# Reordering of the TensorE stream in the relational-layer edge loop: the per-turn output product runs inside the following turn

A Trainium2 kernel in raw Bass, reviewed for correctness before it was run.

## The reference

~~~python
import numpy as np
import jax
import jax.numpy as jnp
def _softmax(x, axis=-1):
    return jax.nn.softmax(x, axis=axis)
def _gelu(x):
    return jax.nn.gelu(x, approximate=True)
def _silu(x):
    return jax.nn.silu(x)
def _sigmoid(x):
    return jax.nn.sigmoid(x)
def _layernorm(x, axis=-1, eps=1e-05):
    m = jnp.mean(x, axis=axis, keepdims=True)
    v = jnp.var(x, axis=axis, keepdims=True)
    return (x - m) / jnp.sqrt(v + eps)
def _scatter_add(tgt, idx, src, axis=0):
    return tgt.at[idx].add(src)
def _segment_sum(src, seg, n):
    return jax.ops.segment_sum(src, seg, n)
kernel_name = 'mk_gnn_preln_d4_gnn_r32_aec227'
def setup_inputs(seed: int=0):
    np.random.seed(seed)
    _w = jnp.asarray
    def _rec_inputs():
        import jax
        import jax.numpy as jnp
        _gk = jax.random.key(seed)
        x = -0.000202 + 1 * jax.random.normal(jax.random.fold_in(_gk, 1), (3125, 64), jnp.float32)
        _s = jax.random.randint(jax.random.fold_in(_gk, 2), (50000,), 0, 3125, jnp.int32)
        _d = jax.random.randint(jax.random.fold_in(_gk, 3), (50000,), 0, 3125, jnp.int32)
        _loop = jnp.arange(3125, dtype=jnp.int32)
        src = jnp.concatenate([_s, _d, _loop])
        dst = jnp.concatenate([_d, _s, _loop])
        _o = jnp.argsort(dst, stable=True)
        src = src[_o]
        dst = dst[_o]
        edge_attr_8 = 0.000254156 + 0.999948 * jax.random.normal(jax.random.fold_in(_gk, 12), (103125, 8), jnp.float32)
        edge_type_16 = jax.random.randint(jax.random.fold_in(_gk, 14), (103125,), 0, 16, jnp.int32)
        return (x, src, dst, edge_attr_8, edge_type_16)
    x, src, dst, edge_attr_8, edge_type_16 = _rec_inputs()
    def _L0_gnn_setup():
        import jax, jax.numpy as jnp
        import numpy as np
        N = 3125
        E = 50000
        DIN = 64
        DOUT = 64
        EPS = 1e-12
        def _sage_conv(x, src, dst, Wl, bl, Wr):
            agg = jax.ops.segment_sum(x[src], dst, num_segments=N)
            return agg @ Wl.T + bl + x @ Wr.T
        key = jax.random.key(seed)
        ks = jax.random.split(key, 10)
        x = jax.random.normal(ks[0], (N, DIN), dtype=jnp.float32)
        edge_index = jax.random.randint(ks[1], (2, E), 0, N, dtype=jnp.int32)
        edge_feature = jax.random.normal(ks[2], (E, 8), dtype=jnp.float32)
        s_in = 1.0 / np.sqrt(DIN)
        s_out = 1.0 / np.sqrt(DOUT)
        W1l = jax.random.uniform(ks[3], (DOUT, DIN), jnp.float32, -s_in, s_in)
        b1l = jax.random.uniform(ks[4], (DOUT,), jnp.float32, -s_in, s_in)
        W1r = jax.random.uniform(ks[5], (DOUT, DIN), jnp.float32, -s_in, s_in)
        W2l = jax.random.uniform(ks[6], (DOUT, DOUT), jnp.float32, -s_out, s_out)
        b2l = jax.random.uniform(ks[7], (DOUT,), jnp.float32, -s_out, s_out)
        W2r = jax.random.uniform(ks[8], (DOUT, DOUT), jnp.float32, -s_out, s_out)
        return {'x': x, 'edge_index': edge_index, 'edge_feature': edge_feature, 'W1l': W1l, 'b1l': b1l, 'W1r': W1r, 'W2l': W2l, 'b2l': b2l, 'W2r': W2r}
    _L0_gnn_all = _L0_gnn_setup()
    _L0_gnn_in = {k: v for k, v in _L0_gnn_all.items() if k in ('W1l', 'b1l', 'W1r', 'W2l', 'b2l', 'W2r')}
    del _L0_gnn_all
    def _L1_gnn_setup():
        import jax, jax.numpy as jnp
        import numpy as np
        N_NODES = 50000
        N_EDGES = 25000
        D_IN = 64
        D_OUT = 64
        NUM_RELS = 16
        key = jax.random.key(seed)
        k1, k2, k3, k4, k5 = jax.random.split(key, 5)
        feat = jax.random.normal(k1, (N_NODES, D_IN), dtype=jnp.float32)
        weight = jax.random.normal(k2, (NUM_RELS, D_IN, D_OUT), dtype=jnp.float32) * 0.05
        src = jax.random.randint(k3, (N_EDGES,), 0, N_NODES, dtype=jnp.int32)
        dst = jax.random.randint(k4, (N_EDGES,), 0, N_NODES, dtype=jnp.int32)
        etypes = jax.random.randint(k5, (N_EDGES,), 0, NUM_RELS, dtype=jnp.int32)
        return {'feat': feat, 'weight': weight, 'src': src, 'dst': dst, 'etypes': etypes}
    _L1_gnn_all = _L1_gnn_setup()
    _L1_gnn_in = {k: v for k, v in _L1_gnn_all.items() if k in ('weight',)}
    del _L1_gnn_all
    def _L2_gnn_setup():
        import jax, jax.numpy as jnp
        import numpy as np
        N_NODES = 50000
        N_EDGES = 25000
        D = 64
        NEG_SLOPE = 0.2
        def _gat_conv(x, src, dst, W, a_src, a_dst, b, n_nodes):
            h = x @ W
            alpha_s = h @ a_src
            alpha_d = h @ a_dst
            e = alpha_s[src] + alpha_d[dst]
            e = jnp.where(e > 0, e, NEG_SLOPE * e)
            m = jax.ops.segment_max(e, dst, num_segments=n_nodes)
            m = jnp.where(jnp.isfinite(m), m, 0.0)
            ex = jnp.exp(e - m[dst])
            s = jax.ops.segment_sum(ex, dst, num_segments=n_nodes)
            alpha = ex / (s[dst] + 1e-16)
            out = jax.ops.segment_sum(alpha[:, None] * h[src], dst, num_segments=n_nodes)
            return out + b
        def _add_self_loops(edge_index, n_nodes):
            loop = jnp.arange(n_nodes, dtype=edge_index.dtype)
            src = jnp.concatenate([edge_index[0], loop])
            dst = jnp.concatenate([edge_index[1], loop])
            return (src, dst)
        key = jax.random.key(seed)
        ks = jax.random.split(key, 16)
        x = jax.random.normal(ks[0], (N_NODES, D), dtype=jnp.float32)
        edge_index = jax.random.randint(ks[1], (2, N_EDGES), 0, N_NODES, dtype=jnp.int32)
        sc = 1.0 / np.sqrt(D)
        def lin(k):
            return jax.random.uniform(k, (D, D), jnp.float32, -sc, sc)
        def att(k):
            return jax.random.uniform(k, (D,), jnp.float32, -sc, sc)
        return {'x': x, 'edge_index': edge_index, 'W1': lin(ks[2]), 'a1s': att(ks[3]), 'a1d': att(ks[4]), 'b1': jnp.zeros((D,), jnp.float32), 'W2': lin(ks[5]), 'a2s': att(ks[6]), 'a2d': att(ks[7]), 'b2': jnp.zeros((D,), jnp.float32), 'W3': lin(ks[8]), 'a3s': att(ks[9]), 'a3d': att(ks[10]), 'b3': jnp.zeros((D,), jnp.float32)}
    _L2_gnn_all = _L2_gnn_setup()
    _L2_gnn_in = {k: v for k, v in _L2_gnn_all.items() if k in ('W1', 'a1s', 'a1d', 'b1', 'W2', 'a2s', 'a2d', 'b2', 'W3', 'a3s', 'a3d', 'b3')}
    del _L2_gnn_all
    def _L3_gnn_setup():
        import jax, jax.numpy as jnp
        import numpy as np
        N_NODES = 3125
        IN_DIM = 64
        HID = 64
        N_EDGES = 50000
        EPS = 1e-05
        SLOPE = 0.01
        def _glorot(key, shape):
            fan_in, fan_out = (shape[1], shape[0])
            lim = jnp.sqrt(6.0 / (fan_in + fan_out))
            return jax.random.uniform(key, shape, jnp.float32, -lim, lim)
        def _sage_mean(h, src, dst, W_self, W_neigh, b):
            msg_sum = jax.ops.segment_sum(h[src], dst, num_segments=N_NODES)
            deg = jax.ops.segment_sum(jnp.ones_like(dst, jnp.float32), dst, num_segments=N_NODES)
            h_neigh = msg_sum / jnp.maximum(deg, 1.0)[:, None]
            return h @ W_self.T + h_neigh @ W_neigh.T + b
        def _bn(h, gamma, beta):
            mu = jnp.mean(h, axis=0)
            var = jnp.mean(jnp.square(h - mu), axis=0)
            return (h - mu) * jax.lax.rsqrt(var + EPS) * gamma + beta
        key = jax.random.key(seed)
        ks = jax.random.split(key, 8)
        x = jax.random.normal(ks[0], (N_NODES, IN_DIM), jnp.float32)
        src = jax.random.randint(ks[1], (N_EDGES,), 0, N_NODES, jnp.int32)
        dst = jax.random.randint(ks[2], (N_EDGES,), 0, N_NODES, jnp.int32)
        edge_index = jnp.stack([src, dst])
        return {'x': x, 'edge_index': edge_index, 'W_self1': _glorot(ks[3], (HID, IN_DIM)), 'W_neigh1': _glorot(ks[4], (HID, IN_DIM)), 'b1': jnp.zeros((HID,), jnp.float32), 'gamma1': jnp.ones((HID,), jnp.float32), 'beta1': jnp.zeros((HID,), jnp.float32), 'W_self2': _glorot(ks[5], (HID, HID)), 'W_neigh2': _glorot(ks[6], (HID, HID)), 'b2': jnp.zeros((HID,), jnp.float32), 'gamma2': jnp.ones((HID,), jnp.float32), 'beta2': jnp.zeros((HID,), jnp.float32)}
    _L3_gnn_all = _L3_gnn_setup()
    _L3_gnn_in = {k: v for k, v in _L3_gnn_all.items() if k in ('W_self1', 'W_neigh1', 'b1', 'gamma1', 'beta1', 'W_self2', 'W_neigh2', 'b2', 'gamma2', 'beta2')}
    del _L3_gnn_all
    return {'x': x, 'src': src, 'dst': dst, 'edge_attr_8': edge_attr_8, 'edge_type_16': edge_type_16, 'L0_gnn_W1l': _L0_gnn_in['W1l'], 'L0_gnn_b1l': _L0_gnn_in['b1l'], 'L0_gnn_W1r': _L0_gnn_in['W1r'], 'L0_gnn_W2l': _L0_gnn_in['W2l'], 'L0_gnn_b2l': _L0_gnn_in['b2l'], 'L0_gnn_W2r': _L0_gnn_in['W2r'], 'L1_gnn_weight': _L1_gnn_in['weight'], 'L2_gnn_W1': _L2_gnn_in['W1'], 'L2_gnn_a1s': _L2_gnn_in['a1s'], 'L2_gnn_a1d': _L2_gnn_in['a1d'], 'L2_gnn_b1': _L2_gnn_in['b1'], 'L2_gnn_W2': _L2_gnn_in['W2'], 'L2_gnn_a2s': _L2_gnn_in['a2s'], 'L2_gnn_a2d': _L2_gnn_in['a2d'], 'L2_gnn_b2': _L2_gnn_in['b2'], 'L2_gnn_W3': _L2_gnn_in['W3'], 'L2_gnn_a3s': _L2_gnn_in['a3s'], 'L2_gnn_a3d': _L2_gnn_in['a3d'], 'L2_gnn_b3': _L2_gnn_in['b3'], 'L3_gnn_W_self1': _L3_gnn_in['W_self1'], 'L3_gnn_W_neigh1': _L3_gnn_in['W_neigh1'], 'L3_gnn_b1': _L3_gnn_in['b1'], 'L3_gnn_gamma1': _L3_gnn_in['gamma1'], 'L3_gnn_beta1': _L3_gnn_in['beta1'], 'L3_gnn_W_self2': _L3_gnn_in['W_self2'], 'L3_gnn_W_neigh2': _L3_gnn_in['W_neigh2'], 'L3_gnn_b2': _L3_gnn_in['b2'], 'L3_gnn_gamma2': _L3_gnn_in['gamma2'], 'L3_gnn_beta2': _L3_gnn_in['beta2']}
def reference(x, src, dst, edge_attr_8, edge_type_16, L0_gnn_W1l, L0_gnn_b1l, L0_gnn_W1r, L0_gnn_W2l, L0_gnn_b2l, L0_gnn_W2r, L1_gnn_weight, L2_gnn_W1, L2_gnn_a1s, L2_gnn_a1d, L2_gnn_b1, L2_gnn_W2, L2_gnn_a2s, L2_gnn_a2d, L2_gnn_b2, L2_gnn_W3, L2_gnn_a3s, L2_gnn_a3d, L2_gnn_b3, L3_gnn_W_self1, L3_gnn_W_neigh1, L3_gnn_b1, L3_gnn_gamma1, L3_gnn_beta1, L3_gnn_W_self2, L3_gnn_W_neigh2, L3_gnn_b2, L3_gnn_gamma2, L3_gnn_beta2):
    import jax
    import jax.numpy as jnp
    def _L0_gnn_ref(x, edge_index, edge_feature, W1l, b1l, W1r, W2l, b2l, W2r):
        import jax, jax.numpy as jnp
        import numpy as np
        N = 3125
        E = 50000
        DIN = 64
        DOUT = 64
        EPS = 1e-12
        def _sage_conv(x, src, dst, Wl, bl, Wr):
            agg = jax.ops.segment_sum(x[src], dst, num_segments=N)
            return agg @ Wl.T + bl + x @ Wr.T
        src, dst = (edge_index[0], edge_index[1])
        h = _sage_conv(x, src, dst, W1l, b1l, W1r)
        h = jax.nn.relu(h)
        nrm = jnp.linalg.norm(h, axis=-1, keepdims=True)
        h = h / jnp.maximum(nrm, EPS)
        out = _sage_conv(h, src, dst, W2l, b2l, W2r)
        return out
    def _L1_gnn_ref(feat, weight, src, dst, etypes):
        import jax, jax.numpy as jnp
        import numpy as np
        N_NODES = 50000
        N_EDGES = 25000
        D_IN = 64
        D_OUT = 64
        NUM_RELS = 16
        num_rels = weight.shape[0]
        h_src = feat[src]
        msg = jnp.zeros((h_src.shape[0], weight.shape[2]), dtype=feat.dtype)
        for r in range(num_rels):
            mask = etypes == r
            msg = msg + h_src * mask[:, None].astype(feat.dtype) @ weight[r]
        out = jax.ops.segment_sum(msg, dst, num_segments=feat.shape[0])
        return out
    def _L2_gnn_ref(x, edge_index, W1, a1s, a1d, b1, W2, a2s, a2d, b2, W3, a3s, a3d, b3):
        import jax, jax.numpy as jnp
        import numpy as np
        N_NODES = 50000
        N_EDGES = 25000
        D = 64
        NEG_SLOPE = 0.2
        def _gat_conv(x, src, dst, W, a_src, a_dst, b, n_nodes):
            h = x @ W
            alpha_s = h @ a_src
            alpha_d = h @ a_dst
            e = alpha_s[src] + alpha_d[dst]
            e = jnp.where(e > 0, e, NEG_SLOPE * e)
            m = jax.ops.segment_max(e, dst, num_segments=n_nodes)
            m = jnp.where(jnp.isfinite(m), m, 0.0)
            ex = jnp.exp(e - m[dst])
            s = jax.ops.segment_sum(ex, dst, num_segments=n_nodes)
            alpha = ex / (s[dst] + 1e-16)
            out = jax.ops.segment_sum(alpha[:, None] * h[src], dst, num_segments=n_nodes)
            return out + b
        def _add_self_loops(edge_index, n_nodes):
            loop = jnp.arange(n_nodes, dtype=edge_index.dtype)
            src = jnp.concatenate([edge_index[0], loop])
            dst = jnp.concatenate([edge_index[1], loop])
            return (src, dst)
        n = x.shape[0]
        src, dst = _add_self_loops(edge_index, n)
        h = _gat_conv(x, src, dst, W1, a1s, a1d, b1, n)
        h = jax.nn.relu(h)
        h = _gat_conv(h, src, dst, W2, a2s, a2d, b2, n)
        h = jax.nn.relu(h)
        return _gat_conv(h, src, dst, W3, a3s, a3d, b3, n)
    def _L3_gnn_ref(x, edge_index, W_self1, W_neigh1, b1, gamma1, beta1, W_self2, W_neigh2, b2, gamma2, beta2):
        import jax, jax.numpy as jnp
        import numpy as np
        N_NODES = 3125
        IN_DIM = 64
        HID = 64
        N_EDGES = 50000
        EPS = 1e-05
        SLOPE = 0.01
        def _glorot(key, shape):
            fan_in, fan_out = (shape[1], shape[0])
            lim = jnp.sqrt(6.0 / (fan_in + fan_out))
            return jax.random.uniform(key, shape, jnp.float32, -lim, lim)
        def _sage_mean(h, src, dst, W_self, W_neigh, b):
            msg_sum = jax.ops.segment_sum(h[src], dst, num_segments=N_NODES)
            deg = jax.ops.segment_sum(jnp.ones_like(dst, jnp.float32), dst, num_segments=N_NODES)
            h_neigh = msg_sum / jnp.maximum(deg, 1.0)[:, None]
            return h @ W_self.T + h_neigh @ W_neigh.T + b
        def _bn(h, gamma, beta):
            mu = jnp.mean(h, axis=0)
            var = jnp.mean(jnp.square(h - mu), axis=0)
            return (h - mu) * jax.lax.rsqrt(var + EPS) * gamma + beta
        src, dst = (edge_index[0], edge_index[1])
        h = _sage_mean(x, src, dst, W_self1, W_neigh1, b1)
        h = jax.nn.leaky_relu(_bn(h, gamma1, beta1), SLOPE)
        h = _sage_mean(h, src, dst, W_self2, W_neigh2, b2)
        h = jax.nn.leaky_relu(_bn(h, gamma2, beta2), SLOPE)
        return h
    edge_index = jnp.stack([src, dst])
    h = jnp.maximum(_layernorm(x, axis=-1), 0.0)
    x = x + _L0_gnn_ref(h, edge_index, edge_attr_8, L0_gnn_W1l, L0_gnn_b1l, L0_gnn_W1r, L0_gnn_W2l, L0_gnn_b2l, L0_gnn_W2r)
    h = jnp.maximum(_layernorm(x, axis=-1), 0.0)
    x = x + _L1_gnn_ref(h, L1_gnn_weight, src, dst, edge_type_16)
    h = jnp.maximum(_layernorm(x, axis=-1), 0.0)
    x = x + _L2_gnn_ref(h, edge_index, L2_gnn_W1, L2_gnn_a1s, L2_gnn_a1d, L2_gnn_b1, L2_gnn_W2, L2_gnn_a2s, L2_gnn_a2d, L2_gnn_b2, L2_gnn_W3, L2_gnn_a3s, L2_gnn_a3d, L2_gnn_b3)
    h = jnp.maximum(_layernorm(x, axis=-1), 0.0)
    x = x + _L3_gnn_ref(h, edge_index, L3_gnn_W_self1, L3_gnn_W_neigh1, L3_gnn_b1, L3_gnn_gamma1, L3_gnn_beta1, L3_gnn_W_self2, L3_gnn_W_neigh2, L3_gnn_b2, L3_gnn_gamma2, L3_gnn_beta2)
    return x
_drawn_inputs = setup_inputs
def setup_inputs(seed=0):
    import zlib
    import numpy as np
    out = dict(_drawn_inputs(seed))
    spreads = {'L2_gnn_b1': (0.0, 0.8),
     'L2_gnn_b2': (0.0, 0.757),
     'L2_gnn_b3': (0.0, 0.282),
     'L3_gnn_b1': (0.0, 2.0),
     'L3_gnn_gamma1': (1.0, 0.6),
     'L3_gnn_beta1': (0.0, 0.548),
     'L3_gnn_b2': (0.0, 2.0),
     'L3_gnn_gamma2': (1.0, 0.6),
     'L3_gnn_beta2': (0.0, 0.449)}
    factors = {'L0_gnn_b1l': 5.374,
     'L2_gnn_W1': 5.837,
     'L2_gnn_a1s': 8.0,
     'L2_gnn_a1d': 64.0,
     'L2_gnn_W2': 4.089,
     'L2_gnn_a2s': 8.0,
     'L2_gnn_a2d': 8.0,
     'L2_gnn_W3': 2.906,
     'L2_gnn_a3s': 8.0,
     'L2_gnn_a3d': 8.0}
    for name, (base, spread) in spreads.items():
        noise = np.random.default_rng([zlib.crc32(name.encode()), seed]).standard_normal(out[name].shape)
        drawn = base * np.exp(spread * noise) if base else spread * noise
        out[name] = jnp.asarray(drawn.astype(out[name].dtype))
    for name, factor in factors.items():
        out[name] = (out[name] * factor).astype(out[name].dtype)
    return out
~~~

## The kernel before

This version passed the check below.

Parts that the change does not touch are left out, as marked.

~~~python
import concourse.bass as bass
from concourse import mybir
from contextlib import ExitStack
FP32 = mybir.dt.float32
FP16 = mybir.dt.float16
BF16 = mybir.dt.bfloat16
I32 = mybir.dt.int32
U32 = mybir.dt.uint32
ALU = mybir.AluOpType
ACT = mybir.ActivationFunctionType
AX = mybir.AxisListType
N = 3125
D = 64
E = 103125
P = 125
NT = N // P
NC = 5
TC = NT // NC
CW = N // NC
ET = 128
GT = 4
GE = ET * GT
ACT_TILES = 2
GB = -(-E // GE)
SIX = 6
G = -(-GB // SIX) * SIX
TURNS = G // SIX
assert GB % 2 == 0 and TURNS % 2 == 0
W = 20
AW = N + W + (N + W) % 2
R = 16
KEY_BASE = 1024
SELECTS = 5
OFFSETS = (0, 1, 4, 2, 3, 5)
FETCHED = {0: 0, 1: 1, 3: 2, 4: 3}
PICKED = {2: 0, 5: 1}
TAIL = 20
PAD_DST = 1 << 20
MAGIC = 12582912.0
LO_SCALE = 2048.0
LN_EPS = 1e-5
RING = TC
POOL_SLOTS = [1, 3]
MATS = ["L0_W1l", "L0_W1r", "L0_W2l", "L0_W2r", "G_W1", "G_W2", "G_W3", "S_self1", "S_neigh1", "S_self2", "S_neigh2"]
VECS = ["L0_b1", "L0_b2", "G_as1", "G_as2", "G_as3", "G_ad1", "G_ad2", "G_ad3", "G_b1", "G_b2", "G_b3",
# ... lines 46 to 54 left out
def gnn(nc, x_in, dst_groups, src_groups, src_tiles, dst_tiles, type_tiles, mats_in, vecs_in, rel_in, out):
    ctx = ExitStack()
    with ctx:
        names = set()
        def sem(name, scope=None):
            assert name not in names, name
            names.add(name)
            return (scope or ctx).enter_context(nc.semaphore(name))
        def sb(name, shape, dt, scope=None):
            return (scope or ctx).enter_context(nc.sbuf_tensor(name, shape, dt))
# ... lines 65 to 73 left out
        psum = ctx.enter_context(nc.psum_tensor("psum", [128, 8, 512], FP32))
# ... lines 75 to 91 left out
        key_table = nc.dram_tensor("key_table", [2 * 128, GE], FP16, kind="Internal").ap()
# ... lines 93 to 213 left out
        passes = nc.values_load(npass[0:1, 0:1], min_val=1, max_val=N // W + 1)
        with nc.Fori(0, passes):
            with nc.Block() as block:
                @block.vector
                def _(dve):
# ... lines 219 to 238 left out
                    one_hots(1, 1)
                    with dve.Fori(1, GB // 2) as i:
                        for half in range(2):
                            dve.wait_ge(s_outer, 2 * i + half - 1)
# ... lines 243 to 246 left out
                def _(pool):
                    def add_window(g, half):
                        base = pool.value_load(base_row[0:1, bass.ds(g, 1)], min_val=0, max_val=N)
                        pool.wait_ge(s_window, g + 1)
                        if not (isinstance(g, int) and g == 0):
                            pool.wait_ge(s_added, g)
                        win = adj[:, :, bass.ds(base, W)]
# ... lines 254 to 256 left out
                    add_window(1, 1)
                    with pool.Fori(1, GB // 2) as i:
                        for half in range(2):
                            add_window(2 * i + half, half)
                    pool.wait_ge(s_added, GB)
                @block.scalar
                def _(act):
# ... lines 264 to 268 left out
                    def relus(g, half):
                        act.wait_ge(s_sq, g + 1)
                        act.activation(src_hot[:, half, 0:ACT_TILES, :], square[:, half, :, :], ACT.Relu, bias=1.0,
                                       scale=-2.0).then_inc(s_src, 1)
                    def copy_window(g, half, first):
                        act.wait_ge(s_outer, g + 1)
                        if not first:
                            act.wait_ge(s_added, g - 1)
                        act.activation(window[:, half, :], psum[0:P, half, 0:W * NT], ACT.Copy).then_inc(s_window, 1)
# ... lines 278 to 280 left out
                    relus(1, 1)
                    def groups(i, first):
                        for half in range(2):
                            g = 2 * i + half
                            act.wait_ge(s_src, g - 1)
                            one_hots(g, half)
                            copy_window(g - 2, half, first)
                            relus(g, half)
                    groups(1, True)
                    with act.Fori(2, GB // 2) as i:
                        groups(i, False)
                    copy_window(GB - 2, 0, False)
                    copy_window(GB - 1, 1, False)
                @block.tensor
                def _(pe):
# ... lines 296 to 303 left out
                    group(1, 1)
                    with pe.Fori(1, GB // 2) as i:
                        g = 2 * i
                        pe.wait_ge(s_window, g - 1)
# ... lines 308 to 315 left out
        def layer_norm_relu(tag, h, tmp, loops=None, dmas=()):
            s_c, s_var, s_std = sem(tag + "_ln_chain"), sem(tag + "_ln_var"), sem(tag + "_ln_std")
            with nc.Block() as block:
                if dmas:
                    s_moved = sem(tag + "_moved")
                    @block.sync
                    def _(sp):
                        for to, origin in dmas:
                            sp.dma_start(to, origin).then_inc(s_moved, 16)
                        sp.wait_ge(s_moved, 16 * len(dmas))
                if loops is not None:
                    s_loops = sem(tag + "_self_loops")
                    @block.gpsimd
                    def _(pool):
                        flat = adj[:, :, :].rearrange("p t n -> p (t n)")
                        for lo, hi in ((0, TAIL), (TAIL, NT)):
                            if lo == TAIL:
                                pool.wait_ge(s_reload, 16)
                            with pool.Fori(lo, hi) as t:
                                own = flat[:, bass.ds(t * (AW + P), P)]
                                pool.tensor_tensor(own, own, ident[0:P, 0:P], loops).then_inc(s_loops, 1)
# ... lines 337 to 351 left out
                def _(act):
                    act.wait_ge(s_var, 1)
                    act.activation(stat[:, 2, :], stat[:, 1, :], ACT.Sqrt).then_inc(s_std, 1)
        def sage_layer(tag, h, hT, agg, parts, scale, z, bias, w_agg, w_self, mean, after_chunk=None, column_sums=False):
            s_scaled, s_high, s_split, s_t, s_tc, s_agg, s_aggc, s_z, s_zc, s_c = (sem(f"{tag}_{n}") for n in (
                "features_scaled", "high_parts_ready", "parts_ready", "transposed", "transpose_copied", "aggregated", "aggregate_copied", "projected",
# ... lines 358 to 360 left out
            with nc.Block() as block:
                @block.vector
                def _(dve):
# ... lines 364 to 377 left out
                    for c in range(NC):
# ... lines 379 to 386 left out
                        else:
                            v.tensor_tensor(zc, pa, over_tiles(bias, TC), ALU.add).then_inc(s_zc, 1)
                        if after_chunk is not None:
                            dve.wait_ge(s_zc, c + 1)
                            after_chunk(link, slice(c * TC, (c + 1) * TC))
# ... lines 392 to 412 left out
                def _(pe):
                    def spmm(c):
# ... lines 415 to 417 left out
                        for k in range(NT):
                            if c == 0 and k % TC == 0:
                                pe.wait_ge(s_split, k // TC + 1)
                            wide = adj[:, k, c * CW:c * CW + 4 * P].rearrange("p (t q) -> p t q", q=P)
# ... lines 422 to 451 left out
                    for c in range(NC + 1):
                        if c < NC:
                            spmm(c)
                            transposes(c)
                        if c >= 2 and column_sums:
                            sums_over_nodes(c - 2)
                        if c >= 1:
# ... lines 459 to 461 left out
        adj_saved = nc.dram_tensor("adj_saved", [P, (NT - TAIL) * AW], FP16, kind="Internal").ap()
# ... lines 463 to 475 left out
        with ExitStack() as scope:
# ... lines 477 to 487 left out
            sage_layer("l0a", h[:, :, :], hT, agg, parts, None, z[:, :, :], vec0("L0_b1"), mat("L0_W1l", 128),
                       mat("L0_W1r"), False, after_chunk=relu_and_squares)
            s_c, s_nrm = sem("l0_norm_chain"), sem("l0_norm")
            with nc.Block() as block:
# ... lines 492 to 502 left out
            sage_layer("l0b", h[:, :, :], hT, agg, parts, None, z[:, :, :], vec0("L0_b2"), mat("L0_W2l", 128),
                       mat("L0_W2r"), False)
            add_residual(nc, sem("l0_residual"), x_sb, z)
        x_saved = nc.dram_tensor("x_saved", [P, NT * D], FP32, kind="Internal").ap()
        x_flat = x_sb[:, :, :].rearrange("p t d -> p (t d)")
        h_parts = x_flat.bitcast(FP16).rearrange("p (t d) -> p t d", d=2 * D)
        table = nc.dram_tensor("h_table", [N, 2 * D], FP16, kind="Internal").ap()
# ... lines 510 to 535 left out
        with ExitStack() as scope:
            RW = R * W
# ... lines 538 to 597 left out
            ENG = mybir.EngineType
            LAST = TURNS - 1
            FREED = {k: pos + 1 for pos, k in FETCHED.items()}
            def static(j, value):
                return isinstance(j, int) and j == value
            with nc.Fori(0, passes):
                with nc.Block() as block:
                    @block.sync
                    def _(sp):
# ... lines 607 to 612 left out
                        keys(1, 1)
                        with sp.Fori(1, TURNS // 2 - 1) as q:
                            for half in range(2):
                                sp.wait_ge(s_sel, NT * (2 * q - 1 + half) + 1)
# ... lines 617 to 619 left out
                    @block.gpsimd
                    def _(pool):
                        def gather(to, index, done):
                            for t in range(GT):
                                pool.indirect_dma_start(
                                    out=to[:, t, :], out_offset=None, in_=table[:, :],
                                    in_offset=bass.IndirectOffsetOnAxis(ap=index[:, t:t + 1], axis=0),
                                ).then_inc(done, 16)
                        def fetch(j, half):
                            if not static(j, 1):
                                pool.wait_ge(s_ix, j - 1)
                            for k in range(4):
                                pool.wait_ge(s_z, SIX * (j - 1) + FREED[k])
                                pool.sem_inc(s_tick, 1)
                                gather(got[:, k, :, :], idx[:, half, k * GT:(k + 1) * GT], s_got[k])
                        pool.tensor_copy(idx[:, 0, :], src_tab[:, 0:4 * GT]).then_inc(s_ix0, 1)
                        pool.tensor_copy(idx_first[:, :], src_tab[:, 4 * GT:6 * GT]).then_inc(s_ix0, 1)
                        pool.tensor_copy(idx[:, 1, :], src_tab[:, SIX * GT:(SIX + 4) * GT]).then_inc(s_ix0, 1)
                        pool.wait_ge(s_ix0, 3)
                        pool.sem_inc(s_tick, 1)
                        for k in range(2):
                            gather(got[:, k, :, :], idx[:, 0, k * GT:(k + 1) * GT], s_got[k])
                        gather(pair_pick[:, 0, :, :], idx_first[:, 0:GT], s_first[0])
                        for k in range(2, 4):
                            gather(got[:, k, :, :], idx[:, 0, k * GT:(k + 1) * GT], s_got[k])
                        gather(pair_pick[:, 1, :, :], idx_first[:, GT:2 * GT], s_first[1])
                        fetch(1, 1)
                        with nc.Fori(1, TURNS // 2, engines=[ENG.Pool], head_slot={ENG.Pool: 0}) as q:
                            fetch(2 * q, 0)
                            fetch(2 * q + 1, 1)
                    @block.scalar
                    def _(act):
                        def square(j, pos):
                            slot = pos % 3
                            act.activation(hot[:, slot, 0, :], rf[:, :], ACT.Square, scale=-1.0,
                                           bias=col_tab[:, bass.ds(j * (SIX * GT) + OFFSETS[pos] * GT, 1)]).then_inc(s_asq, 1)
                        def relu(j, pos):
                            slot = pos % 3
                            act.wait_ge(s_asq, SIX * j + pos + 1)
                            act.activation(hot[:, slot, 0, :], hot[:, slot, 0, :], ACT.Relu, scale=-2.0, bias=1.0)\
                               .then_inc(s_ahot, 1)
                        idx_flat = idx[:, :, :].rearrange("p h c -> p (h c)")
                        def indices(j):
                            act.activation(idx_flat[:, bass.ds((j % 2) * (4 * GT), 4 * GT)],
                                           src_tab[:, bass.ds((j + 2) * (SIX * GT), 4 * GT)], ACT.Copy).then_inc(s_ix, 1)
                        def picked_T_out(j):
                            act.wait_ge(s_selmm, NT * j)
                            for k in range(2):
                                act.activation(picked_T[:, k, :], psum[:, 3 + k, :], ACT.Copy).then_inc(s_pT, 1)
                        def picked_out(j):
                            for k in range(2):
                                act.wait_ge(s_turned, 2 * (j - 1) + k + 1)
                                act.activation(pair_pick[:, k, :, :].rearrange("p t d -> p (t d)"),
                                               psum[:, 5 + k, :], ACT.Copy).then_inc(s_picked, 1)
                        def z_out(j, pos):
                            act.wait_ge(s_z, SIX * j + pos + 1)
                            if pos == 0 and not static(j, 0):
                                act.wait_ge(s_sum, j)
                            act.activation(zs[:, :, pos, :], psum[:, pos % 2, 0:RW].rearrange("p (r w) -> p r w", w=W),
                                           ACT.Copy).then_inc(s_zs, 1)
                        def turn(j, indexed):
                            for pos in range(SIX):
                                if pos == 0 and not static(j, 0):
                                    picked_T_out(j)
                                if pos == 1 and not static(j, 0):
                                    picked_out(j)
                                later = (j, pos + 2) if pos + 2 < SIX else (j + 1, pos + 2 - SIX)
                                if not (static(j, LAST) and pos + 2 >= SIX):
                                    square(*later)
                                z_out(j, pos)
                                if pos == 4 and indexed:
                                    indices(j)
                                if not (static(j, LAST) and pos + 2 >= SIX):
                                    relu(*later)
                        act.wait_ge(s_gc, 7)
                        for pos in range(2):
                            square(0, pos)
                            relu(0, pos)
                        turn(0, True)
                        with nc.Fori(1, LAST - 1, engines=[ENG.Activation], head_slot={ENG.Activation: 0}) as j:
                            turn(j, True)
                        turn(LAST - 1, False)
                        turn(LAST, False)
                    @block.tensor
                    def _(pe):
                        def z(j, pos):
                            n = SIX * j + pos
                            slot, bank = pos % 3, pos % 2
                            pe.wait_ge(s_hot, n + 1)
                            pe.wait_ge(s_ahot, n + 1)
                            if pos in FETCHED:
                                pe.wait_ge(s_got[FETCHED[pos]], 16 * GT * (j + 1))
                                rows = got[:, FETCHED[pos], :, :]
                            else:
                                if static(j, 0):
                                    pe.wait_ge(s_first[PICKED[pos]], 16 * GT)
                                else:
                                    pe.wait_ge(s_picked, 2 * (j - 1) + PICKED[pos] + 1)
                                rows = pair_pick[:, PICKED[pos], :, :]
                            if not (static(j, 0) and pos < 2):
                                pe.wait_ge(s_zs, n - 1)
                            for t in range(GT):
                                last = pe.matmul(psum[:, bank, 0:RW], rows[:, t, :], hot[:, slot, t, :],
                                                 start=(t == 0), stop=(t == GT - 1))
                            last.then_inc(s_z, 1)
                        def outputs(j):
                            pe.wait_ge(s_zs, SIX * j + SIX)
                            if not static(j, 0):
                                pe.wait_ge(s_added, SIX * j)
                            for r in range(R):
                                last = pe.matmul(psum[0:D, 2, 0:SIX * W], rel[:, r, :],
                                                 zs[:, r, :, :].rearrange("p a w -> p (a w)"), start=(r == 0),
                                                 stop=(r == R - 1))
                            last.then_inc(s_sum, 1)
                        def pick(j, lo, hi):
                            for k in range(lo, hi):
                                if k % 2 == 0:
                                    pe.wait_ge(s_sel, NT * j + min(k + 2, NT))
                                for t in range(2):
                                    last = pe.matmul(psum[:, 3 + t, :], h_parts[:, k, :],
                                                     select[0:P, k % SELECTS, t * GE:(t + 1) * GE],
                                                     start=(k == 0), stop=(k == NT - 1), skip_group_check=True)
                                last.then_inc(s_selmm, 1)
                        def turned(j):
                            for k in range(2):
                                pe.wait_ge(s_pT, 2 * (j - 1) + k + 1)
                                for t in range(GT):
                                    edge = slice(t * ET, (t + 1) * ET)
                                    last = pe.matmul(psum[:, 5 + k, edge], picked_T[:, k, edge], ident16[:, :],
                                                     start=True, stop=True)
                                last.then_inc(s_turned, 1)
                        def turn(j):
                            for pos, lo, hi in ((0, 0, 4), (1, 4, 8), (2, 8, 12), (3, 12, 18), (4, 18, 22), (5, 22, NT)):
                                z(j, pos)
                                if pos == 0 and not static(j, 0):
                                    turned(j)
                                if not static(j, LAST):
                                    pick(j, lo, hi)
                            outputs(j)
                        turn(0)
                        with nc.Fori(1, LAST, engines=[ENG.PE], head_slot={ENG.PE: 0}) as j:
                            turn(j)
                        turn(LAST)
                    @block.vector
                    def _(dve):
                        v = nc.vector
                        link = Chain(dve, s_gc)
                        def hots(j, pos):
                            n = SIX * j + pos
                            if not (isinstance(j, int) and n < 3):
                                dve.wait_ge(s_z, n - 2)
                            for t in range(1, GT):
                                last = v.tensor_scalar(hot[:, pos % 3, t, :], rf[:, :],
                                                       col_tab[:, bass.ds(j * (SIX * GT) + OFFSETS[pos] * GT + t, 1)],
                                                       None, ALU.is_equal)
                            last.then_inc(s_hot, 1)
                        def selects(j, lo, hi):
                            if static(j, LAST):
                                return
                            for k in range(lo, hi):
                                if k % 2 == 0 and not (static(j, 0) and k < 4):
                                    dve.wait_ge(s_selmm, NT * j + min(k + 2, NT) - SELECTS)
                                keys = key_row[0:P, bass.ds((j % 2) * (2 * GE), 2 * GE)]
                                v.tensor_scalar(select[0:P, k % SELECTS, :], keys, node_key[:, k:k + 1],
                                                None, ALU.is_equal).then_inc(s_sel, 1)
                        def base_of(j, pos):
                            return dve.value_load(base_row[0:1, bass.ds(SIX * j + OFFSETS[pos], 1)], min_val=0, max_val=N)
                        def add_window(j, pos, base):
                            if pos == 0:
                                dve.wait_ge(s_sum, j + 1)
                            if not static(SIX * j + pos, 0):
                                dve.wait_ge(s_added, SIX * j + pos)
                            win = aggT[:, bass.ds(base, W)]
                            v.tensor_tensor(win, win, psum[0:D, 2, pos * W:(pos + 1) * W], ALU.add).then_inc(s_added, 1)
                        def turn(j):
                            if not static(j, LAST):
                                dve.wait_ge(s_key, 16 * (j + 1))
                            selects(j, 0, 4)
                            hots(j, 1)
                            selects(j, 4, 8)
                            hots(j, 2)
                            for pos in range(SIX):
                                if not static(j, 0):
                                    base = base_of(j - 1, pos)
                                selects(j, 8 + pos, 9 + pos)
                                if not static(j, 0):
                                    add_window(j - 1, pos, base)
                                if pos == 3:
                                    hots(j, 3)
                            selects(j, 14, 18)
                            hots(j, 4)
                            selects(j, 18, 22)
                            hots(j, 5)
                            selects(j, 22, NT)
                            if not static(j, LAST):
                                hots(j + 1, 0)
                        link(v.tensor_scalar(base_row[:, :], basef_row[:, :], pass_off[0:1, 0:1], float(N), ALU.add, ALU.min))
                        link(v.tensor_scalar(dw_tab, d_tab, pass_off[:, 0:1], None, ALU.subtract))
                        link(v.tensor_scalar(col_tab[:, :], dw_tab, 0.0, None, ALU.is_ge))
                        link(v.scalar_tensor_tensor(col_tab[:, :], dw_tab, float(W), col_tab[:, :], ALU.is_lt, ALU.mult))
                        link(v.scalar_tensor_tensor(dw_tab, dw_tab, 1.0, type_tab, ALU.add, ALU.add))
                        link(v.tensor_tensor(col_tab[:, :], col_tab[:, :], dw_tab, ALU.mult))
                        link(v.tensor_scalar(col_tab[:, :], col_tab[:, :], -1.0, None, ALU.add))
                        hots(0, 0)
                        turn(0)
                        with nc.Fori(1, LAST, engines=[ENG.DVE], head_slot={ENG.DVE: 0}) as j:
                            turn(j)
                        turn(LAST)
                        for pos in range(SIX):
                            add_window(LAST, pos, base_of(LAST, pos))
                        link(v.tensor_scalar(pass_off[:, :], pass_off[:, :], float(W), None, ALU.add))
                        dve.wait_ge(s_added, G)
                nc.all_engine_barrier()
                nc.gpsimd.dma_reset()
                nc.all_engine_barrier()
                for s in (s_gc, s_ix0, s_ix, s_tick, s_hot, s_asq, s_ahot, s_z, s_zs, s_sum, s_added, s_sel, s_selmm, s_picked,
                          s_pT, s_turned, *s_got, *s_first, s_key):
                    nc.sync.sem_clear(s)
                nc.all_engine_barrier()
            s_t, s_x, s_xb = sem("l1_agg_transposed"), sem("l1_x_added"), sem("l1_x_back")
            with nc.Block() as block:
                @block.sync
                def _(sp):
                    sp.dma_start(x_flat, x_saved).then_inc(s_xb, 16)
                    sp.dma_start(adj_tail, adj_saved).then_inc(s_reload, 16)
                @block.tensor
                def _(pe):
                    for c in range(NC):
                        if c >= 2:
                            pe.wait_ge(s_x, c - 1)
                        for t in range(TC):
                            node = c * CW + t * P
                            last = pe.transpose(psum[0:P, c % 2, t * D:(t + 1) * D], aggT[:, node:node + P], ident[0:D, 0:D])
                        last.then_inc(s_t, 1)
                @block.vector
                def _(dve):
                    dve.wait_ge(s_xb, 16)
                    for c in range(NC):
                        dve.wait_ge(s_t, c + 1)
                        tiles = slice(c * TC, (c + 1) * TC)
                        part = psum[0:P, c % 2, 0:TC * D].rearrange("p (t d) -> p t d", d=D)
                        nc.vector.tensor_tensor(x_sb[:, tiles, :], x_sb[:, tiles, :], part, ALU.add).then_inc(s_x, 1)
                    dve.wait_ge(s_x, NC)
        edge_scope.close()
        vecs = sb("vecs", [P, len(VECS) - 2, D], FP32)
        with ExitStack() as scope:
            o_all = sb("gat_o", [P, NT, D + 1], FP32, scope)
            hx = sb("gat_hx", [P, NT, D + 1], FP32, scope)
            ring = sb("gat_ring", [P, RING, CW], FP32, scope)
            rrow = sb("gat_rows", [P, 2, 2, CW], FP32, scope)
            oT = sb("gat_oT", [D + 1, CW], FP32, scope)
            row_table = nc.dram_tensor("row_table", [NC, 2 * CW], FP32, kind="Internal").ap()
# ... lines 872 to 882 left out
            def gat_sem(name):
                if name not in gat_sems:
                    gat_sems[name] = sem(name)
                return gat_sems[name]
# ... lines 887 to 902 left out
        with ExitStack() as scope:
# ... lines 904 to 910 left out
            bound_col = sb("l3_bound_col", [128, 2], FP32, scope)
            def batch_norm_lrelu(tag, gamma, beta, scale_next=False):
                s_c, s_sq, s_sumsq, s_var, s_std = (sem(f"{tag}_{n}") for n in (
                    "bn_chain", "bn_squares", "bn_sum_squares", "bn_var", "bn_std"))
# ... lines 915 to 977 left out
def gat_layer(nc, sem, b):
# ... lines 979 to 1047 left out
    def max_step(dve, k, out, dst):
        if isinstance(k, int) and k == 0:
            return nc.vector.tensor_scalar(out, adj[:, 0, dst], a_unit[:, 0:1], None, ALU.min)
        return nc.vector.scalar_tensor_tensor(out, adj[:, bass.ds(k, 1), dst].rearrange("p a q -> p (a q)"),
                                              a_unit[:, bass.ds(k, 1)], out, ALU.min, ALU.max)
    def shifts(link, first, count):
        tiles = slice(first * TC, (first + count) * TC)
        m, log, ad = m_max[:, tiles], m_log[:, tiles], a_d[:, tiles]
        v3 = lambda ap: ap.rearrange("p (c t) -> p c t", t=TC)
        r1, r2 = (rr[:, first:first + count, k, :] for k in range(2))
        v = nc.vector
        link(v.tensor_scalar(m, m, -0.5, ext[:, 4:5], ALU.add, ALU.mult))
# ... lines 1060 to 1063 left out
    with nc.Block() as block:
        @block.vector
        def _(dve):
            v = nc.vector
            both = slice(0, 2 * CW)
            max_step(dve, 0, mx, both).then_inc(s_m, 1)
            with dve.Fori(1, NT) as k:
                dve.wait_ge(s_m, k)
                max_step(dve, k, mx, both).then_inc(s_m, 1)
# ... lines 1073 to 1096 left out
        def _(pe):
            if b["layer"] == 0:
                pe.wait_ge(s_one, 1)
            first, last_k = b["layer"] * NT // 3, (b["layer"] + 1) * NT // 3 - 1
            def degrees(k):
                for t in range(NT):
                    last = pe.matmul(psum[0:P, 7, t:t + 1], adj[:, bass.ds(k, 1), t * P:(t + 1) * P]
                                     .rearrange("p a q -> p (a q)"), b["ones16"][:, 0:1],
                                     start=(isinstance(k, int) and k == first and t == 0),
                                     stop=(isinstance(k, int) and k == last_k and t == NT - 1), skip_group_check=True)
                return last
            degrees(first)
            with pe.Fori(first + 1, last_k) as k:
                degrees(k)
            degrees(last_k).then_inc(s_deg, 1)
# ... lines 1112 to 1136 left out
    LAG = 2
    def pool_slots(c):
        return list(range(RING)) if c + 2 < NC else [1, 3]
    def dve_slots(c):
        return [s for s in range(RING) if s not in pool_slots(c)]
    def turn(slots, c, i, s):
        return sum(len(slots(a)) for a in range(c)) * (NT // RING) + i * len(slots(c)) + slots(c).index(s) + 1
    with nc.Block() as block:
# ... lines 1145 to 1155 left out
        def _(dve):
            v = nc.vector
            link = Chain(dve, s_nc)
            def exponent(c, k, s):
                n = c * NT + k
                if not (c == 0 and isinstance(k, int)):
                    dve.wait_ge(s_mm, n - RING + 1)
                v.scalar_tensor_tensor(ring[:, s, :], rrow[:, c % 2, 1, :], k_s[:, bass.ds(k, 1)], rrow[:, c % 2, 0, :],
# ... lines 1164 to 1171 left out
            def next_max(c, k):
                if c + 2 >= NC:
                    return
                if not (isinstance(k, int) and k == 0):
                    dve.wait_ge(s_next, c * NT + k)
                elif c > 0:
                    dve.wait_ge(s_next, c * NT)
                half = c % 2
                max_step(dve, k, mx[:, half * CW:(half + 1) * CW], slice((c + 2) * CW, (c + 3) * CW)).then_inc(s_next, 1)
            def turns(c, lo, hi):
                with dve.Fori(lo, hi) as i:
                    for s in range(RING):
                        exponent(c, i * RING + s, s)
# ... lines 1185 to 1209 left out
        def _(pool):
            for c in range(NC):
                def mask(k, s):
                    pool.wait_ge(s_exp, c * NT + k + 1)
                    pool.tensor_tensor(ring[:, s, :], ring[:, s, :], adj[:, bass.ds(k, 1), c * CW:(c + 1) * CW]
                                       .rearrange("p a q -> p (a q)"), ALU.mult).then_inc(s_wp, 1)
                with pool.Fori(0, NT // RING) as i:
                    for s in pool_slots(c):
                        mask(i * RING + s, s)
        @block.scalar
        def _(act):
            def exp(c, i, s):
                k = i * RING + s
                act.wait_ge(s_pre, c * NT + k + 1)
                if s in pool_slots(c):
                    act.activation(ring[:, s, :], ring[:, s, :], ACT.Relu, scale=-1.0,
                                   bias=neg_a_s[:, bass.ds(k, 1)]).then_inc(s_bound, 1)
                    act.wait_ge(s_bound, turn(pool_slots, c, i, s))
                    act.activation(ring[:, s, :], ring[:, s, :], ACT.Exp, scale=-1.0).then_inc(s_exp, 1)
                else:
# ... lines 1230 to 1233 left out
            def sums_in(c):
                act.wait_ge(s_ot, c + 1)
                act.activation(o_all[:, c * TC:(c + 1) * TC, :],
                               psum[0:P, 6, 0:TC * (D + 1)].rearrange("p (t d) -> p t d", d=D + 1), ACT.Copy).then_inc(s_oc, 1)
            def turns(c, lo, hi):
                with act.Fori(lo, hi) as i:
                    for s in range(RING):
                        exp(c, i, s)
# ... lines 1242 to 1261 left out
        def _(pe):
            def product(c, k):
                i, s = divmod(k, RING)
                if s in pool_slots(c):
                    pe.wait_ge(s_wp, turn(pool_slots, c, i, s))
                else:
                    pe.wait_ge(s_w, turn(dve_slots, c, i, s))
                o = blocks(2 * (c % 2))
                for out_part, weights in ((o[0:D + 1, 0:4, 0:P], tiled(ring[:, s, 0:4 * P])),
# ... lines 1271 to 1282 left out
            for c in range(NC):
                if c >= 2:
                    pe.wait_ge(s_oT, c - 1)
                for k in range(NT):
                    product(c, k)
                    if 2 <= c + 1 < NC and k == RING - 1:
                        pe.wait_ge(s_next, c * NT)
                        half = (c + 1) % 2
# ... lines 1291 to 1293 left out
                        last.then_inc(s_nt, 1)
                    if c > 0 and k == 2 * RING:
                        transposes(c - 1)
                    if 2 <= c + 1 < NC and k == NT - 8:
                        pe.wait_ge(s_nc, 5 * c)
                        pe.transpose(psum[0:2 * TC, 7, 0:P], rr[:, c + 1, :, :].rearrange("p k t -> p (k t)"), ident[0:P, 0:P])\
# ... lines 1300 to 1326 left out
def kernel(**inputs):
# ... lines 1328 to 1356 left out
    arrays = {"in_" + k: np.ascontiguousarray(v) for k, v in arrays.items()}
    nc = bacc.Bacc("TRN2", target_bir_lowering=False, num_devices=1)
    args = [nc.dram_tensor(k, v.shape, mybir.dt.from_np(v.dtype), kind="ExternalInput").ap() for k, v in arrays.items()]
    out = nc.dram_tensor("out", (P, NT, D), FP32, kind="ExternalOutput").ap()
# ... lines 1361 to 1364 left out
~~~

## The change

At the end of each turn TensorE used to wait for ScalarE to copy out the last of six edge products before it could run the sixteen-relation output product. The change runs that product one turn later, after the first two edge products, the pick transposes and the first four pick steps of the next turn, so the copy-out overlaps useful matmuls. Turn 1 is peeled off the loop because its output product is the first of a pass and has no earlier window additions to wait for, and the last turn's product follows the loop. The pick ranges are redistributed over the new order.

~~~diff
--- before.py
+++ after.py
@@ -721,11 +721,11 @@
                             for t in range(GT):
                                 last = pe.matmul(psum[:, bank, 0:RW], rows[:, t, :], hot[:, slot, t, :],
                                                  start=(t == 0), stop=(t == GT - 1))
                             last.then_inc(s_z, 1)
-                        def outputs(j):
+                        def outputs(j, first=False):
                             pe.wait_ge(s_zs, SIX * j + SIX)
-                            if not static(j, 0):
+                            if not first:
                                 pe.wait_ge(s_added, SIX * j)
                             for r in range(R):
                                 last = pe.matmul(psum[0:D, 2, 0:SIX * W], rel[:, r, :],
                                                  zs[:, r, :, :].rearrange("p a w -> p (a w)"), start=(r == 0),
@@ -748,19 +748,28 @@
                                     last = pe.matmul(psum[:, 5 + k, edge], picked_T[:, k, edge], ident16[:, :],
                                                      start=True, stop=True)
                                 last.then_inc(s_turned, 1)
                         def turn(j):
-                            for pos, lo, hi in ((0, 0, 4), (1, 4, 8), (2, 8, 12), (3, 12, 18), (4, 18, 22), (5, 22, NT)):
+                            z(j, 0)
+                            z(j, 1)
+                            if not static(j, 0):
+                                turned(j)
+                            if not static(j, LAST):
+                                pick(j, 0, 4)
+                            if not static(j, 0):
+                                outputs(j - 1, static(j, 1))
+                            if not static(j, LAST):
+                                pick(j, 4, 10)
+                            for pos, lo, hi in ((2, 10, 14), (3, 14, 18), (4, 18, 22), (5, 22, NT)):
                                 z(j, pos)
-                                if pos == 0 and not static(j, 0):
-                                    turned(j)
                                 if not static(j, LAST):
                                     pick(j, lo, hi)
-                            outputs(j)
                         turn(0)
-                        with nc.Fori(1, LAST, engines=[ENG.PE], head_slot={ENG.PE: 0}) as j:
+                        turn(1)
+                        with nc.Fori(2, LAST, engines=[ENG.PE], head_slot={ENG.PE: 0}) as j:
                             turn(j)
                         turn(LAST)
+                        outputs(LAST)
                     @block.vector
                     def _(dve):
                         v = nc.vector
                         link = Chain(dve, s_gc)
~~~

## The check

The check is the build for the chip, then a run in the instruction-level simulator with its race detector on. The run must end, and the outputs must be finite and agree with the reference within bounds. The ways it can end:

A. it passes
B. a data race: two accesses to the same memory (SBUF, PSUM or DRAM) that nothing orders, a PSUM bank conflict among them
C. a semaphore race: a wait that different increments can meet, or an increment or clear that is not ordered with a wait and can change what the wait sees
D. deadlock or hang: instructions wait on each other for ever, whether the build finds the cycle, the simulator stops, or the run times out
E. NaN or inf turns up in an output or on the way
F. wrong values: finite, but they differ from the reference by more than the check allows
G. a read of memory that was never written or still holds another tile's data, or an access out of bounds
H. the build refuses the kernel: no space, an operand or instruction that the hardware rules do not allow, or a check of the builder such as low-precision accumulation
I. the chip stops the program with an error

## The review, before the run

**zs, the riskiest buffer.** `outputs(j-1)` now reads `zs` after `z(j,0)` and `z(j,1)` have been issued. ScalarE overwrites it in `z_out(j,0)`, which holds on `act.wait_ge(s_sum, j)`, and `outputs(j-1)` makes the j-th `s_sum` increment. Positions 1 to 5 follow in ScalarE order. In the other direction `outputs(j-1)` waits `s_zs >= 6(j-1)+6 = 6j`, which is `z_out(j-1,5)`. Safe.

**Possible cycle through s_sum.** ScalarE stalls in `z_out(j,0)` until `outputs(j-1)`, so everything TensorE does before that must not need later ScalarE work.
- `z(j,1)` has n = 6j+1. It needs `s_zs >= 6j`, and `s_ahot >= 6j+2` from `relu(j,1)`, issued at pos 5 of ScalarE turn j-1.
- `turned(j)` needs `s_pT`, and `picked_T_out(j)` precedes `z_out(j,0)`.
- `z(j,2)` needs `relu(j,2)`, `picked_out(j)` and `s_zs >= 6j+1`, all behind `z_out(j,0)`. It is placed after `outputs(j-1)`. No cycle.

**VectorE against TensorE.** `z(j,1)` needs `hots(j,1)`, which follows `selects(j,0,4)`. Those wait at most for `s_selmm >= 25j-1`, met by the previous turn. `pick(j,0,4)` needs `s_sel` up to 25j+4 and brings `s_selmm` to 25j+4. Selects 4 to 7 need 25j+1 and 25j+3.

Select 8 needs 25j+5, so TensorE must reach pick 4. Before it stands only `outputs(j-1)`, which needs `s_added >= 6(j-1)`, from additions VectorE made in turn j-1. Then `add_window(j-1,0)` gets `s_sum >= j`, select 9 follows, and `pick(j,4,10)` gets its 25j+10.

Selects 10 and 12 need 25j+7 and 25j+9, both inside that range. Select 14 needs 25j+11, after `z(j,2)`, whose `hots(j,2)` came earlier. `hots(j,3)` needs `s_z >= 6j+1`; `hots(j,4)` and `hots(j,5)` need 6j+2 and 6j+3. Later ranges close the same way. Every new `lo` (0, 4, 10, 14, 18, 22) is even, so each begins with its own `s_sel` wait.

**PSUM banks.**
- Banks 0 and 1: `z` waits `s_zs >= n-1`, so the copy-out two products back has finished. `z(j,0)` no longer inherits the old wait for 6j, but bank 0 needs only `z_out(j-1,4)`, that is 6j-1.
- Bank 2: `outputs(j-1)` waits for the additions of turn j-2. `add_window(j-1,0)` waits for `s_sum`.
- Banks 3 and 4: `turned(j)` waits for both `s_pT` counts before `pick(j,0,4)` restarts the groups. The open pick group is now crossed by `outputs`, which is in another bank, as `z` already was.
- Banks 5 and 6: `z(j-1,5)` waited for the last `s_picked` before `turned(j)` writes again.

**First and last turns.** GB is 202, G 204, TURNS 34, LAST 33. Turn 0 issues no output. Turn 1 issues `outputs(0, True)`, and the end-of-pass barrier covers bank 2. The loop runs 2 to 32, `turn(33)` issues `outputs(32)`, then `outputs(LAST)` runs with `s_zs >= 204` and `s_added >= 198`. That is 34 `s_sum` increments; the largest wait is `add_window(33,0)` for 34. `s_z` ends at 204 and `s_selmm` at 825, as before.

**Other buffers.** `got` is released by `s_z`, `hot` by `s_z` and ScalarE order, `picked_T` and `pair_pick` by `s_selmm`, `s_turned` and `s_z`. None relied on `outputs(j-1)` preceding `z(j,0)`. Each changed semaphore has one incrementing engine, and clears stay behind barriers.

**Numerics and build.** Operands, shapes, accumulation order within `outputs` and the order of window additions are unchanged. `j - 1` in wait values is already used in this loop.

**Least trust:** the interlock of `outputs(j-1)`, `add_window(j-1,0)`, select 8 and `pick(j,4,10)`, which works only because the output product comes before pick 8.

Chances: A 91, B 2, C 1, D 3, E 0.5, F 1, G 0.5, H 1, I 0.

Forecast: A.

## The result

The version passed the check.

## An earlier try

An earlier version of this change failed with a data race:

~~~text
PsumBankConflict: PSUM bank conflict (core 0): PE WRITE(psum) and the earlier Activation READ(psum) both use PSUM bank 3, partitions 0-31, and nothing orders them: the earlier instruction is Activation instruction #872 and engine PE is only synchronized with Activation instructions through #868. Two engines may not access one 2048-byte PSUM bank within the same 32-partition quadrant at the same time, reads included and whether or not their bytes overlap (here partitions 0-127 on Activation and 0-127 on PE): the bank is one single-ported RAM per partition and the hardware does not arbitrate. On trn2 the NEFF runs to completion and NRT reports TRAINIUM_NC_ERROR_TYPE_PSUM_COLLISION (NRT_EXEC_COMPLETED_WITH_ERR, code 1004), a colliding read can return corrupted data and a colliding Activation or DVE write is mostly dropped; measured for every pairing of a PE write, an Activation read or write and a DVE read or write in one block, clean across quadrants and across banks. Order the two with a semaphore wait, or put them on different banks. (neuron-cc's scheduler fences such pairs, in a pass concourse does not run; Tile serializes the accesses to each PSUM bank.)
[cut]
~~~

From that version to this one:

~~~diff
--- before.py
+++ after.py
@@ -743,25 +743,32 @@
                         def turned(j):
                             for k in range(2):
                                 pe.wait_ge(s_pT, 2 * (j - 1) + k + 1)
                                 for t in range(GT):
                                     edge = slice(t * ET, (t + 1) * ET)
                                     last = pe.matmul(psum[:, 5 + k, edge], picked_T[:, k, edge], ident16[:, :],
                                                      start=True, stop=True)
                                 last.then_inc(s_turned, 1)
                         def turn(j):
-                            for pos, lo, hi in ((0, 0, 4), (1, 4, 8), (2, 8, 12), (3, 12, 18), (4, 18, 22), (5, 22, NT)):
+                            z(j, 0)
+                            z(j, 1)
+                            if not static(j, 0):
+                                turned(j)
+                            if not static(j, LAST):
+                                pick(j, 0, 4)
+                            if not static(j, 0):
+                                outputs(j - 1, static(j, 1))
+                            if not static(j, LAST):
+                                pick(j, 4, 10)
+                            for pos, lo, hi in ((2, 10, 14), (3, 14, 18), (4, 18, 22), (5, 22, NT)):
                                 z(j, pos)
                                 if not static(j, LAST):
                                     pick(j, lo, hi)
-                                if pos == 0 and not static(j, 0):
-                                    turned(j)
-                                    outputs(j - 1, static(j, 1))
                         turn(0)
                         turn(1)
                         with nc.Fori(2, LAST, engines=[ENG.PE], head_slot={ENG.PE: 0}) as j:
                             turn(j)
                         turn(LAST)
                         outputs(LAST)
                     @block.vector
                     def _(dve):
                         v = nc.vector
~~~

## Which parts matter

Each of these was run through the same check:

- the change without its part at lines 752 to 763 (from `for pos, lo, hi in ((0, 0, 4), (1, 4, 8), (2, 8, 12), (3, 12, 18), (4,`) of the kernel before: passed the check

## Why

**Banks 3 and 4; the earlier try was stopped at bank 3.** In that try `turn(j)` issued `pick(j, lo, hi)` for position 0 and only then `turned(j)`. The first pick step writes `psum[:, 3 + t, :]` with `start=(k == 0)`. ScalarE's `picked_T_out(j)` may still be reading `psum[:, 3 + k, :]`.

The first TensorE wait that covers that read is `pe.wait_ge(s_pT, 2 * (j - 1) + k + 1)` inside `turned(j)`, which came after the write. The tool reported a PE write against an earlier Activation read of bank 3. Among the printed ScalarE lines of this block, only `picked_T_out` reads bank 3.

In this version `turned(j)` stands before `pick(j, 0, 4)`. Both `s_pT` waits pass before either bank is restarted. The version before the change had the same order.

**Banks 0, 1, 2, 5 and 6.**
- `z(j, pos)` waits `s_zs >= n - 1`, so the copy-out two products back has finished.
- `outputs(j - 1)` waits `s_added >= 6(j - 1)` before it rewrites bank 2. `add_window(j - 1, 0)` waits `s_sum >= j` before it reads the bank.
- `z(j - 1, 5)` waits for the last `s_picked` before `turned(j)` rewrites banks 5 and 6.

**`zs`, now read a turn later.** `outputs(j - 1)` waits `s_zs >= 6j`, which is `z_out(j - 1, 5)`. ScalarE's first overwrite, `z_out(j, 0)`, waits `s_sum >= j`, which that same output product supplies. Without `act.wait_ge(s_sum, j)` the copy could overwrite `zs` during the product (not run).

**The position of `outputs(j - 1)` has an upper limit.**
- If `z(j, 2)` were put between `pick(j, 0, 4)` and it, TensorE would stand at `z(j, 2)`, first on `s_ahot >= 6j + 3`, which `relu(j, 2)` supplies after `z_out(j, 0)` in ScalarE's order. ScalarE would stand at `z_out(j, 0)` on `s_sum >= j`. The holder, `outputs(j - 1)`, would be later in TensorE's own code: a cycle (not run).
- If it followed all of `pick(j, 4, 10)`, TensorE would stand at step 8 on `s_sel >= 25j + 10`, which is select 9. VectorE would stand before select 9, at `add_window(j - 1, 0)`, on `s_sum >= j`. The holder would again be later on TensorE (not run).

In the version written, select 8 needs `s_selmm >= 25j + 5`, which is pick step 4, behind `outputs(j - 1)`. That product waits only for additions that VectorE made in turn j - 1 and for ScalarE's copies of turn j - 1, so both engines move on.

**Counts.** TURNS is 34 and LAST is 33. Output products run as 0 in `turn(1)`, 1 to 31 in the loop over 2 to 32, 32 in `turn(33)`, and 33 after it. That is 34 increments of `s_sum`. The largest wait is 34, at `add_window(LAST, 0)`. Omitting the trailing `outputs(LAST)` would leave that wait unmet (not run).

**The run with the reordering left out.** It keeps the old `turn` and only the new `first` argument, which that `turn` never sets, so `outputs(0)` waits for `s_added >= 0`. It passed. The skip on the first product is therefore not what correctness rests on in the old order. Whether turn 1 needs to be peeled in the new order was not run.

**What is not settled.** The step from the failing try to this one also moved `z(j, 1)` and the pick ranges. The tool message and the code, not an isolated run, point to the place of `turned(j)` as the cure. No timing is shown.

## On a chip

By the Trainium skill, "PSUM — Partial Sum Buffer", the hardware does not arbitrate two engines in one bank and quadrant, so on a chip the order rests on the same semaphores that the simulator checked, and in the printed code each of these increments is attached to the producing matmul, activation or vector instruction itself. No chip run is shown, and neither is any gain in speed from overlapping the copy-out.

## The review in hindsight

The forecast was right. The step that decided the point where the earlier try failed is the line "`turned(j)` waits for both `s_pT` counts before `pick(j,0,4)` restarts the groups". It names the wait and the banks, and it depends on code order, which is exactly what the earlier try had reversed.

The review gave its least trust to the interlock of `outputs(j-1)`, `add_window(j-1,0)`, select 8 and `pick(j,4,10)`. That place is tight, and the review's numbers (25j+5 and 25j+10) hold. The fault that the tool reported in an earlier try was in bank 3; the review closed banks 3 and 4 correctly in one sentence. It could have added that no other TensorE wait before `pick(j, 0, 4)` covers ScalarE's read.

## What to carry to other kernels

When a block of matmuls moves within an engine's stream, list the waits inside every block whose neighbours change. A wait in one helper may be the only thing that orders the next helper's PSUM writes, as the `s_pT` waits in `turned` protect `pick`. Check each bank against readers and writers on the other engines, as the Trainium skill, "PSUM — Partial Sum Buffer", asks for by bank and quadrant. For work delayed into the next trip, also follow who waits for its increment and confirm that nothing placed before it needs their later work.
